# A change to a kernel

A Trainium2 kernel in raw Bass. Each change is traced through the code before it is run; then its result is given, and at the end why.

## The inputs

The reference program's inputs, by name, type and shape:

~~~text
L0_attn_x: float32 [1, 2048, 256]
L0_attn_W_qkv: float32 [256, 768]
L0_attn_W_o: float32 [256, 256]
L0_ffn_w_gate_up: float32 [2048, 256]
L0_ffn_w_proj: float32 [256, 1024]
L1_attn_Wq: float32 [256, 256]
L1_attn_bq: float32 [256]
L1_attn_Wk: float32 [256, 256]
L1_attn_bk: float32 [256]
L1_attn_Wv: float32 [256, 256]
L1_attn_bv: float32 [256]
L1_attn_Wo: float32 [256, 256]
L1_attn_bo: float32 [256]
L1_ffn_w_gate: float32 [256, 1024]
L1_ffn_w_up: float32 [256, 1024]
L1_ffn_w_down: float32 [1024, 256]
~~~

## The kernel

This version passes the check below. Parts that the changes do not touch are left out, as marked.

~~~python
from collections import namedtuple
from contextlib import ExitStack
import numpy as np
import concourse.bass as bass
from concourse import mybir
F32 = mybir.dt.float32
F32R = mybir.dt.float32r
BF16 = mybir.dt.bfloat16
ALU = mybir.AluOpType
ACT = mybir.ActivationFunctionType
AX = mybir.AxisListType
P = 128
TOK = 2048
D = 256
NT = TOK // P
BLK = 512
NB = TOK // BLK
TPB = BLK // P
KD = D // P
HEADS = 16
HD = D // HEADS
HID = 4 * D
# ... lines 23 to 25 left out
HG = 4
NG = HEADS // HG
VW = 32
NPAIR = HEADS // 2
HALF = P // 2
Q_PARTS = (0, 0, 1)
K_PARTS = (0, 1, 0)
SECS = len(Q_PARTS)
XROW = 2 * HD
MROWS = 3
# ... lines 36 to 38 left out
def ds(a, n):
    return bass.ds(a, n)
def named(g, nc, prefix, names):
    sems = [nc.alloc_semaphore(name=f"{prefix}_{n}") for n in names.split()]
# ... lines 43 to 56 left out
def is_first(b):
    return isinstance(b, int) and b == 0
def is_last(b):
    return isinstance(b, int) and b == NB - 1
LN_SEMS = "stat aggr var rstd xn tr xhi xlo"
def dve_stats(e, g, s, b):
    for j in range(TPB):
        ins = e.bn_stats(g.stats[:, j, :], g.x[:, ds(b * TPB + j, 1), :].rearrange("p a d -> p (a d)"))
    ins.then_inc(s.stat, 1)
    e.wait_ge(s.stat, b + 1)
    e.tensor_copy(g.fence[:, 0:1], g.stats[:, 0, 0:1])
    for j in range(TPB):
        ins = e.bn_aggr(g.mv[:, j, :], g.stats[:, j, :])
    ins.then_inc(s.aggr, 1)
    e.wait_ge(s.aggr, b + 1)
    e.tensor_scalar(g.var[:, :], g.mv[:, :, 1], LN_EPS, None, ALU.add).then_inc(s.var, 1)
def dve_normalise(e, g, s, b):
    e.wait_ge(s.rstd, b + 1)
    if not is_first(b):
        e.wait_ge(s.tr, b)
    for j in range(TPB):
        ins = e.tensor_scalar(g.xn[:, j, :], g.x[:, ds(b * TPB + j, 1), :].rearrange("p a d -> p (a d)"),
                              g.mv[:, j, 0:1], g.rstd[:, j:j + 1], ALU.subtract, ALU.mult)
    ins.then_inc(s.xn, 1)
def dve_layernorm(e, g, s, b):
    dve_stats(e, g, s, b)
    dve_normalise(e, g, s, b)
def pool_rstd(e, g, s, b):
    e.wait_ge(s.var, b + 1)
    e.tensor_tensor(g.rstd[:, :], g.var[:, :], g.mhalf[:, :], ALU.pow).then_inc(s.rstd, 1)
def pe_transpose(e, g, s, b, src, bank=0):
    for k in range(KD):
# ... lines 89 to 102 stand in the diff
    with ExitStack() as ctx:
        s = named(g, nc, "set", "cst xin w0 w1 w2 wb ab sums sc big neg mag wh df done misc")
        raw = ctx.enter_context(nc.sbuf_tensor("set_raw", [P, NW], F32))
        wb = ctx.enter_context(nc.sbuf_tensor("set_wb", [P, NW], BF16))
        ab = ctx.enter_context(nc.sbuf_tensor("set_abs", [P, NW], BF16))
        ones = ctx.enter_context(nc.sbuf_tensor("set_ones", [P, P], BF16))
# ... lines 109 to 115 left out
        def _(e):
# ... lines 117 to 127 left out
        def _(e):
# ... lines 129 to 132 left out
            for c in range(n):
                cs = slice(c * C, (c + 1) * C)
                e.wait_ge(s.wh, c + 1)
                e.tensor_tensor(what[:, c % SL, :], what[:, c % SL, :], wb[:, cs], ALU.subtract).then_inc(s.df, 1)
                e.wait_ge(s.df, c + 1)
                e.tensor_tensor(g.wt[:, cs], wb[:, cs], what[:, c % SL, :], ALU.add).then_inc(s.done, 1)
            e.wait_ge(s.done, n)
        @block.scalar
        def _(e):
            for c in range(n):
# ... lines 143 to 145 left out
                e.activation(wb[:, c * C:(c + 1) * C], raw[:, c * C:(c + 1) * C], ACT.Copy).then_inc(s.wb, 1)
# ... lines 147 to 149 left out
        def _(e):
# ... lines 151 to 158 left out
        def _(e):
            e.wait_ge(s.cst, 16)
            e.tensor_copy(g.identb[:, :], g.ident[:, :])
            e.tensor_copy(ones[:, :], g.cst[:, P + BLK:2 * P + BLK]).then_inc(s.cst, 1)
            for c in range(n):
                cs = slice(c * C, (c + 1) * C)
                h = c % SL
                e.wait_ge(s.sums, c + 1)
                e.tensor_scalar(sc[:, cs], g.ps[:, c % 4, :], 1.0 / GROUP, 1e-8, ALU.mult, ALU.max).then_inc(s.sc, 1)
                if c >= SL:
                    e.wait_ge(s.done, c - SL + 1)
                e.tensor_scalar(what[:, h, :], wb[:, cs], 0.0, 2.0, ALU.is_gt, ALU.mult).then_inc(s.neg, 1)
                e.wait_ge(s.sc, c + 1)
                e.scalar_tensor_tensor(out=mag[:, h, :], in0=sc[:, cs], scalar=257.0 / 512.0, in1=ab[:, cs],
                                       op0=ALU.mult, op1=ALU.is_lt).then_inc(s.big, 1)
                e.wait_ge(s.big, c + 1)
                e.tensor_tensor(mag[:, h, :], mag[:, h, :], sc[:, cs], ALU.mult).then_inc(s.mag, 1)
                e.wait_ge(s.mag, c + 1)
                e.wait_ge(s.neg, c + 1)
                e.scalar_tensor_tensor(out=what[:, h, :], in0=what[:, h, :], scalar=-1.0, in1=mag[:, h, :],
                                       op0=ALU.add, op1=ALU.mult).then_inc(s.wh, 1)
# ... lines 180 to 182 left out
def split_phase(nc, g, name, splits, loads=(), small=()):
    with ExitStack() as ctx:
        s = named(g, nc, name, "w hi lo sm")
        C = 1024
        block = ctx.enter_context(nc.Block())
        def pieces():
# ... lines 189 to 193 left out
        def _(e):
            fetch(e, s.w, loads)
            for dst, src in small:
                e.dma_start(dst, src).then_inc(s.sm, 16)
            if small:
                e.wait_ge(s.sm, 16 * len(small))
        @block.scalar
        def _(e):
            for i, c, m in pieces():
                if loads and i == len(splits) - len(loads) and c == 0:
                    e.wait_ge(s.w, 16 * len(loads))
                raw, hi, _ = splits[i]
                e.activation(hi[:, c:c + m], raw[:, c:c + m], ACT.Copy).then_inc(s.hi, 1)
        @block.vector
        def _(e):
            for q, (i, c, m) in enumerate(pieces()):
                raw, hi, lo = splits[i]
                e.wait_ge(s.hi, q + 1)
                e.tensor_tensor(lo[:, c:c + m], raw[:, c:c + m], hi[:, c:c + m].bitcast(F32), ALU.subtract).then_inc(s.lo, 1)
            e.wait_ge(s.lo, q + 1)
def ffn_phase(nc, g, name, ternary, out=None, ahead=()):
# ... lines 215 to 217 left out
    with ExitStack() as ctx:
        s = named(g, nc, name, names)
        def sb(n, shape, dt):
            return ctx.enter_context(nc.sbuf_tensor(f"{name}_{n}", shape, dt))
        g.xh, g.xl = sb("xh", [P, KD, BLK], F32R), sb("xl", [P, KD, BLK], F32R)
# ... lines 223 to 244 left out
        xp, hp = [g.xh, g.xl], [hh, hl]
        block = ctx.enter_context(nc.Block())
        @block.tensor
        def _(e):
            def gate_up(b, c):
# ... lines 250 to 255 left out
                for half in range(2):
                    col = half * HID + c * P
                    for k in range(KD):
                        if c == 0 and half == 0:
                            e.wait_ge(s.xlo, b * KD + k + 1)
                        for q, (w, x) in enumerate(terms):
                            ins = e.matmul(g.ps[:, slots[c] + half, :], w_up[w][:, k, col:col + P], xp[x][:, k, :],
                                           start=k == 0 and q == 0, stop=k == KD - 1 and q == len(terms) - 1)
                ins.then_inc(s.gu, 1)
            def down(b, u, tiles=range(TPB)):
# ... lines 266 to 268 left out
                for j in tiles:
                    todo = [(i, w, x) for i in range(GCH) for w, x in terms]
                    for q, (i, w, x) in enumerate(todo):
                        ins = e.matmul(g.ps[:, 6 + j // 2, (j % 2) * D:(j % 2 + 1) * D], hp[x][:, u, i, j * P:(j + 1) * P],
# ... lines 273 to 276 left out
            def squares(b):
                e.wait_ge(s.sqc, b * NCH + NCH)
                for j in range(TPB):
                    for u in range(2):
                        ins = e.matmul(g.ps[:, 4, j:j + 1], ssq[:, u, j * P:(j + 1) * P], g.one_col[:, :],
                                       start=j == 0 and u == 0, stop=u == 1, skip_group_check=True)
                ins.then_inc(s.sqs, 1)
            def transposes(b):
                e.wait_ge(s.xn, b + 1)
                if not is_first(b):
                    if ternary and not (isinstance(b, int) and b == 1):
                        e.wait_ge(s.ms, b - 1)
                    if not ternary:
                        e.wait_ge(s.mul, b * NCH - 3)
                pe_transpose(e, g, s, b, lambda j, k: g.xn[:, j, k * P:(k + 1) * P], TB)
# ... lines 292 to 317 left out
        def _(e):
# ... lines 319 to 365 left out
        def _(e):
# ... lines 367 to 377 left out
            PAIRS = [(0, 1), (0, 2), (0, 3), (1, 2), (1, 3), (2, 3)]
            def choose(b, u, i):
                un = b * 2 + u
                if i == 0:
                    e.wait_ge(s.abs, b * NCH + u * GCH + GCH)
                if i < 2:
                    for q in range(3 * i, 3 * i + 3):
                        ins = e.tensor_tensor(win[:, q, :], ab[:, u, PAIRS[q][0], :], ab[:, u, PAIRS[q][1], :], ALU.is_ge)
# ... lines 386 to 392 left out
                else:
                    e.wait_ge(s.sum, un + 1)
# ... lines 395 to 397 left out
                    e.tensor_tensor(rank[:, 3, :], rank[:, 3, :], win[:, 5, :], ALU.add).then_inc(s.rank, 1)
                    e.wait_ge(s.rank, un + 1)
                    for m, (bound, op) in enumerate([(1.5, ALU.is_gt), (0.5, ALU.is_gt), (-0.5, ALU.is_gt), (1.5, ALU.is_lt)]):
                        e.scalar_tensor_tensor(out=ab[:, u, m, :], in0=rank[:, m, :], scalar=bound, in1=h32[:, u, m, :],
                                               op0=op, op1=ALU.mult).then_inc(s.keep, 1)
            def mean_squares(b):
                e.wait_ge(s.sqs, b + 1)
                e.tensor_scalar(ms[:, :], g.ps[:, 4, 0:TPB], 4.0 / HID, 4.0 * RMS_EPS, ALU.mult, ALU.add).then_inc(s.ms, 1)
            def residual(b):
# ... lines 407 to 409 left out
                for j in range(TPB):
                    xt = g.x[:, ds(b * TPB + j, 1), :].rearrange("p a d -> p (a d)")
                    ins = e.scalar_tensor_tensor(out=xt, in0=g.ps[:, 6 + j // 2, (j % 2) * D:(j % 2 + 1) * D],
                                                 scalar=inv[:, j:j + 1] if ternary else 0.5, in1=xt, op0=ALU.mult, op1=ALU.add)
                ins.then_inc(s.res, 1)
# ... lines 415 to 452 left out
        def _(e):
            def lo(b, c):
                e.wait_ge(s.hhi, b * NCH + c + 1)
                e.tensor_tensor(hl[:, c // GCH, c % GCH, :], hs[:, c // GCH, c % GCH, :],
                                hh[:, c // GCH, c % GCH, :].bitcast(F32), ALU.subtract).then_inc(s.hlo, 1)
            def sum_squares(b, u):
                for i in range(1, GCH):
                    n = b * NCH + u * GCH + i
                    e.wait_ge(s.sq, n + 1)
                    if i == 1:
                        if u == 0 and not is_first(b):
                            e.wait_ge(s.sqs, b)
                        e.tensor_tensor(ssq[:, u, :], sq[:, 0, :], sq[:, 1, :], ALU.add).then_inc(s.sqc, 2)
                    else:
                        e.wait_ge(s.sqc, n)
                        e.tensor_tensor(ssq[:, u, :], ssq[:, u, :], sq[:, i % 2, :], ALU.add).then_inc(s.sqc, 1)
# ... lines 469 to 492 left out
        if out is not None:
            @block.sync
            def _(e):
                for b in range(NB):
                    e.wait_ge(s.res, b + 1)
                    e.dma_start(out.rearrange("(t p) d -> p t d", p=P)[:, b * TPB:(b + 1) * TPB, :],
                                g.x[:, b * TPB:(b + 1) * TPB, :]).then_inc(s.out, 16)
                e.wait_ge(s.out, 16 * NB)
        else:
            @block.sync
# ... lines 503 to 525 stand in the diff
    cp = [s.cp0, s.cp1, s.cp2, s.cp3, s.cp4, s.cp5]
    def section(sec):
# ... lines 528 to 536 stand in the diff
        def body(b):
            for m in range(NM):
                if rope and not (is_first(b) and m < 2):
                    e.wait_ge(s.za, 2 * (b * NM + m - 1))
                if not rope and not is_first(b):
                    e.wait_ge(s.r1, (b - 1) * NM + m + 1)
                for swapped in range(2 if rope else 1):
                    col = swapped * 3 * D + m * P
                    bank = 2 + 2 * (m % 2) + swapped if rope else 2 + m
                    for k in range(KD):
# ... lines 547 to 573 stand in the diff
            body(b)
    def scalar(e):
        def body(b):
            for m in range(NM):
                if rope:
                    e.wait_ge(s.zc, b * NM + m + 1)
                else:
# ... lines 581 to 640 stand in the diff
        e.memset(g.v[:, :, :, HD:HD + 1], 1.0).then_inc(s.vinit, 1)
        def body(b):
            if not is_last(b):
# ... lines 644 to 687 stand in the diff
    def parts_stored(e):
        for n in range(NM * NB - NS, NM * NB):
            e.wait_ge(cp[slot(n // NM, n % NM)], stored(n // NM, n % NM))
    def keys_loaded(e, b):
# ... lines 692 to 705 stand in the diff
        s = named(g, nc, name, names)
        def sb(n, shape, dt, c=ctx):
# ... lines 708 to 722 stand in the diff
        SB, OB = 3, 7
        QLOAD = (2 * SECS + 2) * 16
        STEPS = [(qb, hg) for qb in range(NB) for hg in range(NG)]
        NS = len(STEPS)
        first = [0]
        mbase = [0]
        for qb, _ in STEPS:
            first.append(first[-1] + TPB * (qb + 1))
            mbase.append(mbase[-1] + HG // 2 * TPB * (qb + 1))
# ... lines 732 to 737 stand in the diff
        def maxima_place(st):
            return max(0, 2 * (first[st] - LEAD))
        def row_place(st):
            return maxima_place(st) + 2
        def out_place(st):
            return 2 * first[st + 1] + LAG + 1
        def due(p):
            for st in range(NS):
                end = maxima_place(st)
                if p < end:
                    begin = maxima_place(st - 1)
                    return mbase[st] + -(-(mbase[st + 1] - mbase[st]) * (p - begin) // (end - begin))
            return mbase[NS]
        def max_item(k):
            st = max(i for i in range(NS) if mbase[i] <= k)
            qb = STEPS[st][0]
            p, rest = divmod(k - mbase[st], TPB * (qb + 1))
            t, c = divmod(rest, qb + 1)
            return st, qb, p, t, c, BLK if c < qb else (t + 1) * P
        def rows_of(h):
            return slice(h % 2 * HALF, h % 2 * HALF + g.krows)
        def key_tile(st, u):
            qb = STEPS[st][0]
            return (TPB * qb + u, u * P) if u < TPB else (u - TPB, 0)
        def pv_halves(off):
            w = BLK - off
# ... lines 764 to 786 stand in the diff
                if k == mbase[st]:
                    if qb == 0:
                        e.wait_ge(s.qrest if hg else s.ql, QLOAD)
                    else:
# ... lines 791 to 797 stand in the diff
                    for m in range(2 if c == qb else 0):
                        e.matmul(g.ps[:, bank + x, w - P:w], g.tri[half, (2 + m) * P:(3 + m) * P],
                                 g.tri[half, m * P:(m + 1) * P], start=m == 0, stop=False, skip_group_check=True)
                for x in range(2):
                    e.matmul(g.ps[:, bank + x, 0:w], qt[rows_of(x), pair, t * P:(t + 1) * P],
# ... lines 803 to 809 stand in the diff
                hp = STEPS[st][1] * HG // 2 + half
                if u == 0 and half == 0:
                    e.wait_ge(s.cdma, 32 * (st + 1))
                for x in range(2):
                    i = 4 * un + 2 * half + x
# ... lines 815 to 820 stand in the diff
                    e.matmul(g.ps[:, i % SB, off:BLK], g.kt[rows_of(x), hp, kt * P:(kt + 1) * P],
                             qt[rows_of(x), hp, off:BLK], start=u >= TPB, stop=True,
                             skip_group_check=u < TPB).then_inc(s.st, 1)
            def values(un, half):
                st, u = where(un)
                kt, off = key_tile(st, u)
                tiles = first[st + 1] - first[st]
                cols = pv_halves(off)[half]
                if half == 0:
                    e.wait_ge(s.ex, 4 * un + 4)
                    if u == 0 and st:
                        e.wait_ge(s.ose, st)
                if cols is None:
                    return
                lo, hi = cols
                for h in range(HG):
                    ins = e.matmul(g.ps[h * VW:h * VW + HD + 1, OB, lo:hi], g.v[:, kt, STEPS[st][1] * HG + h, :],
                                   pr[:, un % PB, h, lo:hi], start=u == 0 and half == 0, stop=u == tiles - 1,
                                   skip_group_check=True)
                if hi == BLK:
                    ins.then_inc(s.pv, 1)
            def maxima_rows(st):
                e.wait_ge(s.cfin, st + 1)
                psb = g.ps[:, open_slot(), :].bitcast(BF16)
                for t in range(TPB):
                    ins = e.transpose(psb[0:MROWS * HG, t * P:(t + 1) * P], crow[:, t, :], g.identb[:, :])
                ins.then_inc(s.ct, 1)
                close_slot(s.ctc, st + 1)
            def output(st):
                nonlocal read
                e.wait_ge(s.ose, st + 1)
                bank = open_slot()
                for t in range(TPB):
                    ins = e.transpose(g.ps[:, bank, t * P:(t + 1) * P], osb[:, t * P:(t + 1) * P], g.ident[:, :])
# ... lines 855 to 866 stand in the diff
                    if p == row_place(st):
                        maxima_rows(st)
# ... lines 869 to 889 stand in the diff
            def finish_maxima(st):
                qb = STEPS[st][0]
                e.wait_ge(s.mx, read)
                if st:
                    e.wait_ge(s.cfin, st)
# ... lines 895 to 902 stand in the diff
                po = g.ps[:, slot_bank(ring), :].rearrange("p (t h w) -> p t h w", t=TPB, h=HG)
                e.reciprocal(rinv[:, :, :], po[:, :, :, HD]).then_inc(s.ri, 1)
                e.wait_ge(s.ri, st + 1)
                yv = g.y[:, st * TPB:(st + 1) * TPB, :].rearrange("p t (h d) -> p t h d", h=HG)
                e.tensor_tensor(yv, po[:, :, :, 0:HD], rinv[:, :, :].unsqueeze(3).broadcast_to([P, TPB, HG, HD]),
# ... lines 908 to 916 stand in the diff
                for st in range(1, NS):
                    if p == row_place(st):
                        ring += 1
                for st in range(NS - 1):
                    if p == out_place(st):
                        normalise(st)
            normalise(NS - 1)
            e.wait_ge(s.mx, read)
        @block.gpsimd
        def _(e):
            kv.gpsimd(e)
            cr = crow[:, :, :].rearrange("p t (r a h) -> p a h r t", r=2, a=MROWS)
            whole, rest = [t[:, :, :].rearrange("p (h r) t -> p h r t", r=2) for t in (cneg, crem)]
            for st in range(NS):
# ... lines 931 to 933 left out
                e.tensor_copy(cr[:, 0], whole).then_inc(s.cp, 1)
                e.wait_ge(s.cp, 3 * st + 1)
                e.tensor_tensor(rest, whole, cr[:, 0], ALU.subtract).then_inc(s.cp, 1)
                e.wait_ge(s.cp, 3 * st + 2)
                e.tensor_copy(cr[:, 1], rest).then_inc(s.cp, 1)
                e.wait_ge(s.cp, 3 * st + 3)
                e.tensor_tensor(cr[:, 2], rest, cr[:, 1], ALU.subtract).then_inc(s.cfin, 1)
# ... lines 941 to 947 stand in the diff
                    e.wait_ge(s.cdma, 32 * st)
                psb = g.ps[:, bank, :].bitcast(BF16)
                e.activation(ctt[:, :], psb[0:MROWS * HG, 0:BLK], ACT.Copy).then_inc(s.ctc, 1)
            def exps(un, half):
                st, u = where(un)
                off = key_tile(st, u)[1]
                for x in range(2):
                    h = 2 * half + x
                    i = 4 * un + h
# ... lines 957 to 963 stand in the diff
            def copy_out(st):
                e.wait_ge(s.pv, first[st + 1])
                if st:
# ... lines 967 to 973 stand in the diff
                ring += due(p + 1) - due(p)
                for st in range(1, NS):
                    if p == row_place(st):
                        rows(st, slot_bank(ring))
                        ring += 1
                for st in range(NS - 1):
                    if p == out_place(st):
                        ring += 1
                    if p == 2 * first[st + 1] + LAG - 1:
                        copy_out(st)
            copy_out(NS - 1)
        @block.sync
        def _(e):
            def load_q(qb, hg, n, loaded):
                pairs, toks = slice(hg // 2, (hg + n) // 2), slice(qb * BLK, (qb + 1) * BLK)
                for sec in range(SECS):
                    src = a["qk_scratch"][Q_PARTS[sec], 0, hg * HD:(hg + n) * HD, toks].rearrange("(h r d) t -> r d h t", r=2, d=HD)
                    for r in range(2):
                        row = r * HALF + sec * HD + (sec == 2) * (g.bias_rows + MROWS)
                        e.dma_start(qt[row:row + HD, pairs, :].bitcast(F32), src[r]).then_inc(loaded, 16)
                for r in range(2):
                    e.dma_start(qt[r * HALF + XROW:r * HALF + mrow + MROWS, pairs, :].bitcast(F32),
                                qx[:, hg:hg + n, toks].rearrange("x (h r) t -> r x h t", r=2)[r]).then_inc(loaded, 16)
            def rows(st):
                hg = STEPS[st][1]
                e.wait_ge(s.ctc, st + 1)
                for r in range(2):
                    e.dma_start(qt[r * HALF + mrow:r * HALF + mrow + MROWS, hg * HG // 2:(hg + 1) * HG // 2, :].bitcast(F32),
                                ctt[r * MROWS * HG // 2:(r + 1) * MROWS * HG // 2, :].bitcast(F32)).then_inc(s.cdma, 16)
            def first_queries(e, rest):
                if rest:
                    load_q(0, HG, HEADS - HG, s.qrest)
                else:
                    kv.queries_stored(e, 0)
# ... lines 1008 to 1017 stand in the diff
                    if st == 1:
                        e.wait_ge(s.qrest, QLOAD)
                    kv.queries_stored(e, qb + 1)
                    load_q(qb + 1, hg * HG, HG, s.ql)
            e.wait_ge(s.cdma, 32 * NS)
def project_phase(nc, g, name, bias, loads=()):
    with ExitStack() as ctx:
        s = named(g, nc, name, "tr xhi xlo o res" + (" w0 w1 whi wlo" if loads else ""))
        def sb(n, shape, dt):
            return ctx.enter_context(nc.sbuf_tensor(f"{name}_{n}", shape, dt))
        yh, yl = sb("yh", [P, 2, KD, BLK], F32R), sb("yl", [P, 2, KD, BLK], F32R)
        wo = [t[:, :].rearrange("p (k n) -> p k n", k=KD) for t in (g.wo_h, g.wo_l)]
        yp = [yh, yl]
        C = 1024
        splits = [(loads[0][2], g.wgu_h, g.wgu_l), (loads[1][2], g.wdn_h, g.wdn_l)] if loads else []
# ... lines 1033 to 1035 left out
        def _(e):
            yv = g.y[:, :, :].rearrange("p (b a t) c -> p b a t c", b=NB, a=NG)
            def transposes(b):
                if b >= 2:
                    e.wait_ge(s.xlo, (b - 1) * KD)
                for a in range(NG):
                    k, r = a // (NG // KD), a % (NG // KD) * HG * HD
                    for j in range(TPB):
                        ins = e.matmul(g.ps[r:r + HG * HD, 2 * (b % 2) + k, j * P:(j + 1) * P], yv[:, b, a, j, :],
                                       g.ident[:, :], start=True, stop=True)
                ins.then_inc(s.tr, 1)
            def project(b):
                e.wait_ge(s.xlo, b * KD + KD)
                for j in range(TPB):
# ... lines 1050 to 1052 left out
                    for q, (k, w, x) in enumerate(todo):
                        ins = e.matmul(g.ps[:, 4 + j, 0:D], yp[x][:, b % 2, k, j * P:(j + 1) * P], wo[w][:, k, :],
                                       start=q == 0, stop=not bias and q == len(todo) - 1)
                    if bias:
                        ins = e.matmul(g.ps[:, 4 + j, 0:D], g.one_row[:, :], g.brow[:, D:2 * D], start=False, stop=True)
                    ins.then_inc(s.o, 1)
# ... lines 1059 to 1064 left out
        def _(e):
            for b in range(NB):
# ... lines 1067 to 1069 left out
                for k in range(KD):
                    e.activation(yh[:, b % 2, k, :], g.ps[:, 2 * (b % 2) + k, :], ACT.Copy).then_inc(s.xhi, 1)
                if loads and b >= 2:
                    e.wait_ge((s.w0, s.w1)[b - 2], 16)
                    for i, cut in cuts:
                        if i == b - 2:
                            raw, hi, _ = splits[i]
                            e.activation(hi[:, cut], raw[:, cut], ACT.Copy).then_inc(s.whi, 1)
        @block.gpsimd
        def _(e):
            for q, (i, cut) in enumerate(cuts):
                raw, hi, lo = splits[i]
                e.wait_ge(s.whi, q + 1)
                e.tensor_tensor(lo[:, cut], raw[:, cut], hi[:, cut].bitcast(F32), ALU.subtract).then_inc(s.wlo, 1)
            if cuts:
                e.wait_ge(s.wlo, len(cuts))
        @block.vector
        def _(e):
            def low_parts(b):
                for k in range(KD):
                    e.wait_ge(s.xhi, b * KD + k + 1)
                    e.tensor_tensor(yl[:, b % 2, k, :], g.ps[:, 2 * (b % 2) + k, :], yh[:, b % 2, k, :].bitcast(F32),
                                    ALU.subtract).then_inc(s.xlo, 1)
            low_parts(0)
            for b in range(NB):
                if b < NB - 1:
                    low_parts(b + 1)
                for j in range(TPB):
                    e.wait_ge(s.o, b * TPB + j + 1)
                    xt = g.x[:, b * TPB + j, :]
                    e.tensor_tensor(xt, g.ps[:, 4 + j, 0:D], xt, ALU.add).then_inc(s.res, 1)
            e.wait_ge(s.res, NB * TPB)
        @block.sync
        def _(e):
# ... lines 1104 to 1108 left out
def build(nc, a, out):
    with ExitStack() as ctx:
        def sb(n, shape, dt, c=ctx):
            return c.enter_context(nc.sbuf_tensor(n, shape, dt))
        g = Shared()
        g.sems = []
        g.ps = ctx.enter_context(nc.psum_tensor("psum", [P, 8, 512], F32))
# ... lines 1116 to 1137 left out
                g.bqk, g.brow = sb("bqk", [P, 8], F32, c), sb("brow", [1, 2 * D], F32, c)
# ... lines 1139 to 1170 left out
def shape_constants():
# ... lines 1172 to 1196 left out
    rope = np.stack([np.tile(np.cos(angle).T, (P // HD, 1)), np.tile((np.sin(angle) * sign).T, (P // HD, 1))])
    return {"consts": consts, "tri": tri.astype(bf), "in_kx": kx, "in_qx_alibi": qx,
            "in_qx_rope": np.zeros((MROWS, HEADS, TOK), f32), "rope": rope.astype(f32)}
def kernel(**inputs):
# ... lines 1201 to 1225 left out
    a["qk_scratch"] = nc.dram_tensor("qk_scratch", (2, 2, D, TOK), F32, kind="Internal").ap()
# ... lines 1227 to 1232 left out
~~~

## The check

Each version is built for the chip and then run in the instruction-level simulator with its race detector on. The run must end, and the outputs must be finite and agree with the reference within bounds. A version can fail by a data race, a semaphore race, a deadlock, NaN or inf, wrong values, a read of memory that it has not written, or a refusal by the build. The simulator fills memory that was never written with NaN and refuses most reads of bytes that still belong to an earlier tile.

## Change 1, to the kernel above

~~~diff
--- before.py
+++ after.py
@@ -89,14 +89,16 @@
         for j in range(TPB):
             ins = e.transpose(g.ps[:, bank + k, j * P:(j + 1) * P], src(j, k), g.ident[:, :])
     ins.then_inc(s.tr, 1)
-def act_hi(e, g, s, b, bank=0):
+def act_hi(e, g, s, b, bank=0, half=None):
     e.wait_ge(s.tr, b + 1)
+    xh = g.xh if half is None else g.xh[:, half]
     for k in range(KD):
-        e.activation(g.xh[:, k, :], g.ps[:, bank + k, :], ACT.Copy).then_inc(s.xhi, 1)
-def dve_lo(e, g, s, b, bank=0):
+        e.activation(xh[:, k, :], g.ps[:, bank + k, :], ACT.Copy).then_inc(s.xhi, 1)
+def dve_lo(e, g, s, b, bank=0, half=None):
+    xh, xl = (g.xh, g.xl) if half is None else (g.xh[:, half], g.xl[:, half])
     for k in range(KD):
         e.wait_ge(s.xhi, b * KD + k + 1)
-        e.tensor_tensor(g.xl[:, k, :], g.ps[:, bank + k, :], g.xh[:, k, :].bitcast(F32), ALU.subtract).then_inc(s.xlo, 1)
+        e.tensor_tensor(xl[:, k, :], g.ps[:, bank + k, :], xh[:, k, :].bitcast(F32), ALU.subtract).then_inc(s.xlo, 1)
 def setup_phase(nc, g, a):
     NW = KD * 2 * HID + NCH * D
     C = 512
@@ -503,23 +505,25 @@
             def _(e):
                 fetch(e, s.next, ahead)
                 e.wait_ge(s.next, 16 * len(ahead))
-Projections = namedtuple("Projections", "tensor scalar vector gpsimd sync queries_stored parts_stored keys_loaded "
-                         "banks_read")
+Projections = namedtuple("Projections", "tensor scalar vector gpsimd sync load_k queries_stored parts_stored keys_loaded "
+                         "pairs_read values_read")
 def projections(nc, g, name, rope, a, sb, splits, small):
+    NS = 6
     names = LN_SEMS + " sm whi wlo qk p0 r1 v vev vtab vinit cp0 cp1 cp2 cp3 cp4 cp5 kl" + (" za zc tab" if rope else "")
     s = named(g, nc, name, names)
     g.xn = sb("xn", [P, TPB, D], F32)
-    g.xh, g.xl = sb("xh", [P, KD, BLK], F32R), sb("xl", [P, KD, BLK], F32R)
+    g.xh, g.xl = sb("xh", [P, 2, KD, BLK], F32R), sb("xl", [P, 2, KD, BLK], F32R)
     n_w = KD * (5 if rope else 3) * D
     wqkv_h, wqkv_l = sb("w_h", [P, n_w], F32R), sb("w_l", [P, n_w], F32R)
     NM = 4
-    NS = 6 if rope else 5
-    parts = sb("parts", [P, NS, 2, BLK], F32R)
     C = 1024
     splits = [(splits[0], wqkv_h, wqkv_l), (splits[1], g.wo_h, g.wo_l)]
     pieces = [(i, c, min(C, raw.shape[1] - c)) for i, (raw, _, _) in enumerate(splits) for c in range(0, raw.shape[1], C)]
+    first_pieces = sum(1 for i, _, _ in pieces if i == 0)
     spare = g.y[:, :, :].rearrange("p a c -> p (a c)").rearrange("p (s n) -> p s n", n=BLK)
-    z, zb, cs = spare[:, 0:NM, :], spare[:, NM:NM + 2, :], spare[:, NM + 2:NM + 4, :]
+    own = sb("parts", [P, NS if rope else NS - 4, 2, BLK], F32R)
+    if rope:
+        z, zb, cs = spare[:, 0:2, :], spare[:, 2:4, :], spare[:, 4:8, :].rearrange("p (b t) n -> p b t n", b=2)
     wq = [t[:, :].rearrange("p (k n) -> p k n", k=KD) for t in (wqkv_h, wqkv_l)]
     xp = [g.xh, g.xl]
     terms = [(0, 0), (0, 1), (1, 0)]
@@ -528,9 +532,14 @@
         return sec * HD + (sec == 2) * (g.bias_rows + MROWS)
     def slot(b, m):
         return (b * NM + m) % NS
+    def parts(b, m):
+        q = slot(b, m)
+        if rope:
+            return own[:, q, :, :]
+        return own[:, q, :, :] if q < NS - 4 else spare[:, 2 * (q - NS + 4):2 * (q - NS + 5), :].bitcast(F32R)
     def stored(b, m):
         return 16 * ((b * NM + m) // NS + 1)
-    def tensor(e):
+    def tensor(e, first_products):
         def transposes(b):
             e.wait_ge(s.xn, b + 1)
             pe_transpose(e, g, s, b, lambda j, k: g.xn[:, j, k * P:(k + 1) * P])
@@ -547,27 +556,29 @@
                         if m == 0 and not swapped:
                             e.wait_ge(s.xlo, b * KD + k + 1)
                         for q, (w, x) in enumerate(terms):
-                            ins = e.matmul(g.ps[:, bank, :], wq[w][:, k, col:col + P], xp[x][:, k, :],
+                            ins = e.matmul(g.ps[:, bank, :], wq[w][:, k, col:col + P], xp[x][:, b % 2, k, :],
                                            start=k == 0 and q == 0, stop=k == KD - 1 and q == len(terms) - 1)
                 ins.then_inc(s.qk, 1)
-            if rope and not is_last(b):
-                transposes(b + 1)
+                if is_last(b):
+                    first_products(m)
+                elif m == 2:
+                    transposes(b + 1)
             if not is_first(b):
                 e.wait_ge(s.vev, 2 * b)
             for j in range(TPB):
                 dst = g.ps[:, 6 + j // 2, (j % 2) * D:(j % 2 + 1) * D]
                 todo = [(k, w, x) for k in range(KD) for w, x in terms]
                 for q, (k, w, x) in enumerate(todo):
-                    ins = e.matmul(dst, xp[x][:, k, j * P:(j + 1) * P], wq[w][:, k, 2 * D:3 * D],
+                    ins = e.matmul(dst, xp[x][:, b % 2, k, j * P:(j + 1) * P], wq[w][:, k, 2 * D:3 * D],
                                    start=q == 0, stop=not rope and q == len(todo) - 1)
                 if rope:
                     ins = e.matmul(dst, g.one_row[:, :], g.brow[:, 0:D], start=False, stop=True)
                 if j % 2:
                     ins.then_inc(s.v, 1)
-            if not rope and not is_last(b):
-                transposes(b + 1)
+                if is_last(b):
+                    first_products(NM + j)
         transposes(0)
-        e.wait_ge(s.wlo, len(pieces))
+        e.wait_ge(s.wlo, first_pieces)
         if small:
             e.wait_ge(s.sm, 16 * len(small))
         for b in range(NB):
@@ -581,60 +592,71 @@
                     e.wait_ge(s.qk, b * NM + m + 1)
                 if b * NM + m >= NS:
                     e.wait_ge(cp[slot(b, m)], stored(b, m) - 16)
-                e.activation(parts[:, slot(b, m), 0, :], z[:, m, :] if rope else g.ps[:, 2 + m, :], ACT.Copy).then_inc(s.p0, 1)
+                e.activation(parts(b, m)[:, 0, :], z[:, m % 2, :] if rope else g.ps[:, 2 + m, :], ACT.Copy).then_inc(s.p0, 1)
+                if m == 2 and not is_last(b):
+                    act_hi(e, g, s, b + 1, half=(b + 1) % 2)
             for v in range(2):
                 e.wait_ge(s.v, b * 2 + v + 1)
                 e.activation(g.v[:, b * TPB + 2 * v:b * TPB + 2 * v + 2, :, 0:HD],
                              g.ps[:, 6 + v, :].rearrange("p (j h d) -> p j h d", j=2, d=HD), ACT.Copy).then_inc(s.vev, 1)
-            if not is_last(b):
-                act_hi(e, g, s, b + 1)
         for i, c, m in pieces:
             raw, hi, _ = splits[i]
             e.activation(hi[:, c:c + m], raw[:, c:c + m], ACT.Copy).then_inc(s.whi, 1)
-        act_hi(e, g, s, 0)
+        act_hi(e, g, s, 0, half=0)
+        e.wait_ge(s.wlo, len(pieces))
         for b in range(NB):
             body(b)
-    def vector(e):
+    def vector(e, first_maxima):
         def rotate(b, m):
             n = b * NM + m
             slot = 2 + 2 * (m % 2)
             if m == 0:
                 e.wait_ge(s.tab, 32 * b + 32)
             e.wait_ge(s.qk, n + 1)
-            e.scalar_tensor_tensor(out=z[:, m, :], in0=g.ps[:, slot, :], scalar=g.bqk[:, m:m + 1], in1=cs[:, 0, :],
+            e.scalar_tensor_tensor(out=z[:, m % 2, :], in0=g.ps[:, slot, :], scalar=g.bqk[:, m:m + 1], in1=cs[:, b % 2, 0, :],
                                    op0=ALU.add, op1=ALU.mult).then_inc(s.za, 1)
             if not (is_first(b) and m < 2):
                 e.wait_ge(s.zc, n - 1)
             e.scalar_tensor_tensor(out=zb[:, m % 2, :], in0=g.ps[:, slot + 1, :], scalar=g.bqk[:, NM + m:NM + m + 1],
-                                   in1=cs[:, 1, :], op0=ALU.add, op1=ALU.mult).then_inc(s.za, 1)
+                                   in1=cs[:, b % 2, 1, :], op0=ALU.add, op1=ALU.mult).then_inc(s.za, 1)
         def remainder(b, m):
             e.wait_ge(s.p0, b * NM + m + 1)
-            e.tensor_tensor(parts[:, slot(b, m), 1, :], z[:, m, :] if rope else g.ps[:, 2 + m, :],
-                            parts[:, slot(b, m), 0, :].bitcast(F32), ALU.subtract).then_inc(s.r1, 1)
+            e.tensor_tensor(parts(b, m)[:, 1, :], z[:, m % 2, :] if rope else g.ps[:, 2 + m, :],
+                            parts(b, m)[:, 0, :].bitcast(F32), ALU.subtract).then_inc(s.r1, 1)
         def body(b):
-            if not is_last(b):
-                dve_stats(e, g, s, b + 1)
             for m in range(NM):
                 if rope:
                     rotate(b, m)
+                    if m == NM - 1 and not is_last(b):
+                        dve_lo(e, g, s, b + 1, half=(b + 1) % 2)
                     if m:
                         remainder(b, m - 1)
                 else:
                     remainder(b, m)
-                if not is_last(b) and m == 1:
+                    if m == 2 and not is_last(b):
+                        dve_lo(e, g, s, b + 1, half=(b + 1) % 2)
+                if not is_last(b) and m == 0:
                     dve_normalise(e, g, s, b + 1)
+                if is_last(b):
+                    first_maxima(m)
             if rope:
                 remainder(b, NM - 1)
-            if not is_last(b):
-                dve_lo(e, g, s, b + 1)
+            if b + 2 < NB:
+                dve_stats(e, g, s, b + 2)
+            if is_last(b):
+                for j in range(TPB):
+                    first_maxima(NM + j)
         dve_layernorm(e, g, s, 0)
         for q, (i, c, m) in enumerate(pieces):
             raw, hi, lo = splits[i]
             e.wait_ge(s.whi, q + 1)
             e.tensor_tensor(lo[:, c:c + m], raw[:, c:c + m], hi[:, c:c + m].bitcast(F32), ALU.subtract).then_inc(s.wlo, 1)
-        dve_lo(e, g, s, 0)
+        dve_lo(e, g, s, 0, half=0)
+        dve_stats(e, g, s, 1)
         if small:
             e.wait_ge(s.sm, 16 * len(small))
+        if rope:
+            e.wait_ge(s.wlo, len(pieces))
         for b in range(NB):
             body(b)
     def gpsimd(e):
@@ -644,44 +666,46 @@
                 pool_rstd(e, g, s, b + 1)
             for m in range(NM if rope else 0):
                 e.wait_ge(s.za, 2 * (b * NM + m + 1))
-                e.tensor_tensor(z[:, m, :], z[:, m, :], zb[:, m % 2, :], ALU.add).then_inc(s.zc, 1)
+                e.tensor_tensor(z[:, m % 2, :], z[:, m % 2, :], zb[:, m % 2, :], ALU.add).then_inc(s.zc, 1)
         pool_rstd(e, g, s, 0)
         for b in range(NB):
             body(b)
+    def load_k(e, b):
+        for c in range(NM // 2, NM):
+            e.wait_ge(cp[slot(b, c)], stored(b, c))
+        for sec in range(SECS):
+            src = a["qk_scratch"][K_PARTS[sec], 1, :, ds(b * BLK, BLK)].rearrange("(h r d) t -> r d h t", r=2, d=HD)
+            for r in range(2):
+                row = r * HALF + section(sec)
+                e.dma_start(g.kt[row:row + HD, :, ds(b * BLK, BLK)].bitcast(F32), src[r]).then_inc(s.kl, 16)
     def sync(e, first_queries):
         def tables(b):
             for t in range(2):
-                e.dma_start(cs[:, t, :], a["rope"][t, :, ds(b * BLK, BLK)]).then_inc(s.tab, 16)
-        def load_k(b):
-            for c in range(NM // 2, NM):
-                e.wait_ge(cp[slot(b, c)], stored(b, c))
-            for sec in range(SECS):
-                src = a["qk_scratch"][K_PARTS[sec], 1, :, ds(b * BLK, BLK)].rearrange("(h r d) t -> r d h t", r=2, d=HD)
-                for r in range(2):
-                    row = r * HALF + section(sec)
-                    e.dma_start(g.kt[row:row + HD, :, ds(b * BLK, BLK)].bitcast(F32), src[r]).then_inc(s.kl, 16)
+                e.dma_start(cs[:, b % 2, t, :], a["rope"][t, :, ds(b * BLK, BLK)]).then_inc(s.tab, 16)
         for dst, src in small:
             e.dma_start(dst, src).then_inc(s.sm, 16)
         if rope:
+            e.wait_ge(s.wlo, len(pieces))
             tables(0)
         for r in range(2):
             e.dma_start(g.kt[r * HALF + XROW:r * HALF + XROW + g.bias_rows + MROWS, :, :].bitcast(F32),
                         a["kx"][8 - g.bias_rows:].rearrange("x (h r) t -> r x h t", r=2)[r]).then_inc(s.vtab, 16)
         for b in range(NB):
+            if rope and b < NB - 1:
+                if b:
+                    e.wait_ge(s.za, 2 * NM * b)
+                    e.wait_ge(s.tab, 32 * (b + 1))
+                tables(b + 1)
             for m in range(NM):
-                if rope and m == NM - 1 and b < NB - 1:
-                    e.wait_ge(s.za, 2 * NM * (b + 1))
-                    tables(b + 1)
                 e.wait_ge(s.r1, b * NM + m + 1)
                 dst = a["qk_scratch"][:, m // 2, m % 2 * P:(m % 2 + 1) * P, b * BLK:(b + 1) * BLK]
-                e.dma_start(dst.rearrange("a p t -> p a t"), parts[:, slot(b, m), :, :].bitcast(F32)).then_inc(cp[slot(b, m)], 16)
-                if m == 0 and b:
-                    load_k(b - 1)
-                if m == 1 and b == NB - 2:
+                e.dma_start(dst.rearrange("a p t -> p a t"), parts(b, m).bitcast(F32)).then_inc(cp[slot(b, m)], 16)
+                if b == 1 and m == 0:
+                    load_k(e, 0)
+                if b == 1 and m == 3:
                     first_queries(e, 0)
-                if m == 1 and b == NB - 1:
+                if b == 2 and m == 1:
                     first_queries(e, 1)
-        load_k(NB - 1)
     def queries_stored(e, b):
         for m in range(NM // 2):
             e.wait_ge(cp[slot(b, m)], stored(b, m))
@@ -692,14 +716,16 @@
         if b == 0:
             e.wait_ge(s.vtab, 32)
         e.wait_ge(s.kl, 16 * 2 * SECS * (b + 1))
-    def banks_read(e):
+    def pairs_read(e):
         if rope:
             e.wait_ge(s.za, 2 * NM * NB)
         else:
             e.wait_ge(s.r1, NM * NB)
+    def values_read(e):
         e.wait_ge(s.vev, 2 * NB)
         e.wait_ge(s.vinit, 1)
-    return Projections(tensor, scalar, vector, gpsimd, sync, queries_stored, parts_stored, keys_loaded, banks_read)
+    return Projections(tensor, scalar, vector, gpsimd, sync, load_k, queries_stored, parts_stored, keys_loaded,
+                       pairs_read, values_read)
 def attention_phase(nc, g, name, rope, a, qx, splits, small):
     names = "ql qrest amm mx cfin cm cp ct ctc cdma st ex pv ose ot ri"
     with ExitStack() as ctx:
@@ -708,15 +734,15 @@
             return c.enter_context(nc.sbuf_tensor(f"{name}_{n}", shape, dt))
         qt = sb("qt", [P, NPAIR, BLK], F32R)
         g.v = sb("v", [P, NT, HEADS, HD + 1], F32)
-        with ExitStack() as before:
-            kv = projections(nc, g, f"{name}_kv", rope, a, lambda n, shape, dt: sb(f"kv_{n}", shape, dt, before), splits, small)
-        mrow = XROW + g.bias_rows
-        PB = 3
         mp = sb("maxima", [P, 2, HG, TPB, NB], F32)
         cneg = sb("cneg", [P, HG, TPB], F32)
         crem = sb("crem", [P, HG, TPB], F32)
         crow = sb("crow", [P, TPB, MROWS * HG], BF16)
         ctt = sb("ct", [MROWS * HG, BLK], F32R)
+        with ExitStack() as before:
+            kv = projections(nc, g, f"{name}_kv", rope, a, lambda n, shape, dt: sb(f"kv_{n}", shape, dt, before), splits, small)
+        mrow = XROW + g.bias_rows
+        PB = 3
         osb = sb("o", [P, BLK], F32)
         rinv = sb("rinv", [P, TPB, HG], F32)
         pr = sb("probs", [P, PB, HG, BLK], F32)
@@ -732,6 +758,8 @@
         UNITS = first[-1]
         LAG, LEAD = 3, 4
         PLACES = 2 * UNITS + LAG
+        AHEAD = (0, 0, 1, 1, 1, 1, 2, 2)
+        EARLY = mbase[1] + 2
         def where(unit):
             st = max(i for i in range(NS) if first[i] <= unit)
             return st, unit - first[st]
@@ -764,23 +792,27 @@
             return [(off, off + w // 2), (off + w // 2, BLK)] if w > 2 * P else [(off, BLK), None]
         def slot_bank(r):
             return SB + 2 * (r % 2)
+        def ahead(i):
+            return range(sum(AHEAD[:i]), sum(AHEAD[:i + 1]))
         block = ctx.enter_context(nc.Block())
         @block.tensor
         def _(e):
-            kv.tensor(e)
-            kv.banks_read(e)
             free = [None, None]
             ring = 0
             read = 0
             def open_slot():
                 if free[ring % 2] is not None:
                     e.wait_ge(*free[ring % 2])
+                elif ring:
+                    kv.values_read(e)
+                else:
+                    kv.pairs_read(e)
                 return slot_bank(ring)
             def close_slot(sem, value):
                 nonlocal ring
                 free[ring % 2] = (sem, value)
                 ring += 1
-            def max_products(k):
+            def max_products(k, bank=None):
                 nonlocal read
                 st, qb, p, t, c, w = max_item(k)
                 hg = STEPS[st][1]
@@ -791,7 +823,11 @@
                         e.wait_ge(s.ql, QLOAD * (NG * (qb - 1) + hg + 2))
                     if hg == 0:
                         kv.keys_loaded(e, qb)
-                bank = open_slot()
+                own = bank is None
+                if own:
+                    bank = open_slot()
+                elif k:
+                    e.wait_ge(s.mx, k)
                 pair = hg * HG // 2 + p
                 for x in range(2):
                     half = slice(x * HALF, (x + 1) * HALF)
@@ -803,7 +839,11 @@
                              g.kt[rows_of(x), pair, c * BLK:c * BLK + w], start=c < qb, stop=True,
                              skip_group_check=c == qb).then_inc(s.amm, 1)
                 read += 1
-                close_slot(s.mx, read)
+                if own:
+                    close_slot(s.mx, read)
+            def first_products(i):
+                for k in ahead(i):
+                    max_products(k, 0)
             def scores(un, half):
                 st, u = where(un)
                 kt, off = key_tile(st, u)
@@ -815,6 +855,8 @@
                     rows = slice(x * HALF, (x + 1) * HALF)
                     if i >= SB:
                         e.wait_ge(s.ex, i - SB + 1)
+                    elif i < 2:
+                        e.wait_ge(s.mx, mbase[1])
                     for c in range(2 if u < TPB else 0):
                         e.matmul(g.ps[:, i % SB, off:off + P], g.tri[rows, c * P:(c + 1) * P],
                                  g.tri[rows, (2 + c) * P:(3 + c) * P], start=c == 0, stop=False, skip_group_check=True)
@@ -855,12 +897,13 @@
                 ins.then_inc(s.ot, 1)
                 read += 1
                 close_slot(s.mx, read)
-            for k in range(due(0)):
+            kv.tensor(e, first_products)
+            for k in range(mbase[1], EARLY):
                 max_products(k)
             maxima_rows(0)
+            for k in range(EARLY, due(0)):
+                max_products(k)
             for p in range(PLACES):
-                if p < 2 * UNITS:
-                    scores(p // 2, p % 2)
                 for k in range(due(p), due(p + 1)):
                     max_products(k)
                 for st in range(1, NS):
@@ -869,21 +912,23 @@
                 for st in range(NS - 1):
                     if p == out_place(st):
                         output(st)
+                if p < 2 * UNITS:
+                    scores(p // 2, p % 2)
                 if p >= LAG:
                     values((p - LAG) // 2, (p - LAG) % 2)
             output(NS - 1)
         @block.vector
         def _(e):
-            kv.vector(e)
             ring = 0
             read = 0
-            def maxima(k):
+            def maxima(k, bank=None):
                 nonlocal ring, read
                 st, qb, p, t, c, w = max_item(k)
-                bank = slot_bank(ring)
+                if bank is None:
+                    bank = slot_bank(ring)
+                    ring += 1
                 e.wait_ge(s.amm, 2 * k + 2)
                 e.tensor_reduce(mp[:, st % 2, 2 * p:2 * p + 2, t, c], g.ps[:, bank:bank + 2, 0:w], AX.X, ALU.max).then_inc(s.mx, 1)
-                ring += 1
                 read += 1
                 if k + 1 == mbase[st + 1]:
                     finish_maxima(st)
@@ -895,8 +940,13 @@
                 e.tensor_reduce(cneg[:, :, :].rearrange("p h t -> p (h t)"),
                                 mp[:, st % 2, :, :, 0:qb + 1].rearrange("p h t c -> p (h t) c"), AX.X, ALU.max,
                                 negate=True).then_inc(s.cm, 1)
+            def first_maxima(i):
+                for k in ahead(i):
+                    maxima(k, 0)
             def normalise(st):
                 nonlocal ring, read
+                if st == 0:
+                    kv.parts_stored(e)
                 e.wait_ge(s.ot, st + 1)
                 if st == NS - 1:
                     e.wait_ge(s.mx, read)
@@ -908,9 +958,12 @@
                                 ALU.mult).then_inc(s.mx, 1)
                 ring += 1
                 read += 1
-            for k in range(due(0)):
+            kv.vector(e, first_maxima)
+            for k in range(mbase[1], EARLY):
                 maxima(k)
             ring += 1
+            for k in range(EARLY, due(0)):
+                maxima(k)
             for p in range(PLACES):
                 for k in range(due(p), due(p + 1)):
                     maxima(k)
@@ -941,7 +994,7 @@
         @block.scalar
         def _(e):
             kv.scalar(e)
-            ring = due(0)
+            ring = EARLY - mbase[1]
             def rows(st, bank):
                 e.wait_ge(s.ct, st + 1)
                 if st:
@@ -957,7 +1010,7 @@
                     e.wait_ge(s.st, i + 1)
                     if h == 0 and un >= PB:
                         e.wait_ge(s.pv, un - PB + 1)
-                    if h == 0 and un == 1:
+                    if h == 0 and un == 0:
                         kv.parts_stored(e)
                     e.activation(pr[:, un % PB, h, off:BLK], g.ps[:, i % SB, off:BLK], ACT.Exp,
                                  scale=HD ** -0.5).then_inc(s.ex, 1)
@@ -967,7 +1020,7 @@
                     e.wait_ge(s.ot, st)
                 e.activation(osb[:, :], g.ps[:, OB, :], ACT.Copy).then_inc(s.ose, 1)
             rows(0, slot_bank(ring))
-            ring += 1
+            ring = due(0) - mbase[1] + 1
             for p in range(PLACES):
                 if p < 2 * UNITS:
                     exps(p // 2, p % 2)
@@ -1008,10 +1061,13 @@
                     load_q(0, 0, HG, s.ql)
             kv.sync(e, first_queries)
             rows(0)
+            kv.load_k(e, 1)
             for st in range(NS):
                 qb, hg = STEPS[st]
                 if st < NS - 1:
                     rows(st + 1)
+                if st < NB - 2:
+                    kv.load_k(e, st + 2)
                 if qb < NB - 1:
                     e.wait_ge(s.st, 4 * first[st + 1])
                     e.wait_ge(s.ql, QLOAD * (st + 1))
~~~

### Trace

1. The diff in order:
- `act_hi`/`dve_lo` gain `half`, selecting one of two copies of `g.xh`/`g.xl`.
- Projections: six slots. Without rope, two lie in `own` and four in `g.y`. With rope, `z` has two slices, `zb` two, and `cs` has two halves, all in `g.y`.
- PE: transposes after m=2, `first_products` in the last block, and a shorter `wlo` wait.
- ACT/DVE: `act_hi`, `dve_lo`, `dve_stats` and `dve_normalise` move; `first_maxima` is added.
- SP: `tables` runs a block ahead. `load_k(0)` sits at b=1, the others after `kv.sync`. `first_queries` moves to (1,3) and (2,1).
- `banks_read` splits in two. `mp`, `cneg`, `crem`, `crow`, `ctt` are allocated outside `before`.
- Attention: `AHEAD`, `EARLY`, banks 0 and 1 for the first items, ring starts, scores after products, and `parts_stored` at un=0 and st=0.

2. Slots in `g.y`. It holds 16*256 = 4096 floats, or eight 512-slices. Without rope, q=2..5 maps to `spare[0:2]` .. `spare[6:8]`, which fits. With rope, 2+2+4 = 8. If raw weights stage in `g.y` (those lines are left out), ACT waits `wlo, len(pieces)` before its first part. DVE waits it before `rotate`, and SP before `tables(0)`. PE's `first_pieces` covers `wqkv`, the only weights it reads here.

3. Is `z[:, m % 2, :]` overwritten early? DVE issues rotate 0, rotate 1, remainder 0, rotate 2, remainder 1, rotate 3, remainder 2, remainder 3. Rotate 2 follows remainder 0, which waited `p0 >= 1`. ACT's `p0` waited `zc >= 1`, so the Pool add is done too. The remaining read is DVE's own earlier instruction on a strict FIFO queue. `zb` has its wait `zc, n - 1`. Across blocks, rotate(1,0) reuses z[0] after remainder(0,2). Closed.

4. Layernorm state. `dve_stats(1)` runs ahead, then normalise(b+1) at m=0, then stats(b+2) at the end of body b. `mv` is overwritten only after normalise(b+1). `var` is rewritten after DVE waited `rstd >= b+2`. Pool's next `rstd` waits on `var`, whose DVE instruction follows the normalise that read `rstd`. `xn` is rewritten after `tr >= b+1`.

5. Halves of xh/xl. Half (b+1)%2 was last read by block b-1. `act_hi(b+1)` waits `tr >= b+2`, from transposes issued after all PE work of b-1, and matmuls complete in program order. Banks 0/1 are rewritten by transposes(b+1) after PE waited `xlo` to 2b+2. Middle trip b=1: xlo 4, tr 3, half 0. Closed.

6. Cycle in a body? PE's m=3 sits behind transposes(b+1), needing xn from DVE m=0. DVE's `dve_lo(b+1)` after rotate 3 needs ACT after p0(2), which needs zc for m=2 and a store from six items back. None needs remainder 2. Without rope, remainder 2 comes first. No cycle.

7. First items. Sums of AHEAD give k=0 at i=2, 1 at 3, 2 at 4, 3 at 5, 4-5 at 6, 6-7 at 7: eight = mbase[1]. In block 3 PE has waited `xlo >= 8`, so banks 0/1 are free; k>=1 waits `mx, k`. Inputs: `load_k(0)` at (1,0) needs slots 2 and 3 at 16; `first_queries(0)` at (1,3) needs slots 0 and 1 at 16. Neither depends on block 3. Item 8 needs `qrest`, issued at (2,1). DVE takes the same items in the same order.

8. Slot counts. Items 8, 9 use rings 0, 1 (banks 3-4, 5-6); rows(0) uses ring 2 (bank 3). ACT starts at 10-8 = 2. due(0)=16, so six more items bring PE and DVE to 9; ACT sets 16-8+1 = 9. Ring 0 waits `pairs_read`. Ring 1 waits `values_read`, covering banks 6 and 7. Scores i=0,1 wait `mx >= 8`; bank 2 is behind `pairs_read`.

9. Does products before scores hang? Row slot st=1 is used at p=2; the same parity returns at p=4, when scores for p=2 and 3 are issued. The dense stretch has two items per place. At p=18 rows follow both items, then scores(18); p=19 waits `ctc`, which ACT reaches after exps at 18. `output` is at 2*first+4, and `copy_out` needs values at 2*first+2. Open.

10. Later keys: load_k(1) needs slots 0,1 at 32; load_k(2) slots 4,5 at 32; load_k(3) slots 2,3 at 48. Item 32 at p=16 needs kl 192 and ql 2*QLOAD. SP's st=0 trip needs ctc 2 and sixteen scores, done by p=7. Reachable.

11. Shared semaphores. `tables(0)` and, at b=0, `tables(1)` are issued with no wait between them, since `wait_ge(s.tab, ...)` is under `if b:`. Could DVE's `tab >= 32` be met by mixed increments? On the chip, yes: the Trainium skill, in its DMA page, warns that two DMAs in flight sharing one semaphore can pass early. Does the check object? The version before issued load_k(0), load_k(1), load_k(2) on `kl`, with no `kl` wait between them. PE waited `kl >= 96`, and it passed. That is the same shape: one issuing queue, one semaphore, an intermediate value. The two table loads have equal shapes in issue order. This stays the principal doubt; load_k(1)/load_k(2) share it.

12. Table reuse: `tables(b+1)` for b>=1 waits `za >= 8b`, the end of rotate on b-1, last user of that half.

13. Freed memory. `pr` lies over projection buffers. ACT now waits `parts_stored` at un=0; slots of n=10..15 are all six, at their last counts. DVE waits it before `rinv` and before y is overwritten at st=0. `cneg`, `mp` and the Pool buffers are now outside `before`, as early maxima require. PE's reads of weights precede the scores that release exp.

14. Space. Without rope the projection stack shrinks: +8192 for halves, -12288 for slots, plus about 2.8 KB moved out. With rope it grows by about 10.9 KB. Global allocations are left out, so the total cannot be formed.

15. Operands: `g.xh[:, half]` yields [P, KD, BLK]. DVE's two-bank reduce has one PSUM input; remainder still has at most one PSUM input. Nothing new is illegal.

16. Weighing: no certain fault is found. The riskiest new access is PE writing banks 0/1 during projections, closed by `e.wait_ge(s.xlo, b * KD + k + 1)` and `e.wait_ge(s.mx, k)`. The residual risks are the `tab` wait as a semaphore race, then unseen rope space. The forecast is a pass.

Verdict before the run: it passes the check (chance of passing: 70 in 100).

### Result

The version failed with a semaphore race.

~~~text
SemaphoreRace: DVE (I-17776) waits for semaphore $169 l1_att_kv_tab >= 32, which can be met by SP (I-20491) (incremented it to 16), SP (I-20492) (incremented it to 32) and also by SP (I-20495) (incremented it to 48), SP (I-20496) (incremented it to 64): on hardware the wait may pass after either.
~~~

## Trying a fix

Step 11 found this. SP's increments of `tab` to 48 and 64 are `tables(1)`; DVE's wait counts only 16 and 32, from `tables(0)`. The repair tried here orders each later batch after the counted increments, for `tables` and likewise for `load_k(2)` against `load_k(1)` on `kl`.

~~~diff
--- before.py
+++ after.py
@@ -672,4 +672,6 @@
             body(b)
     def load_k(e, b):
+        if b:
+            e.wait_ge(s.kl, 16 * 2 * SECS * b)
         for c in range(NM // 2, NM):
             e.wait_ge(cp[slot(b, c)], stored(b, c))
@@ -695,5 +697,5 @@
                 if b:
                     e.wait_ge(s.za, 2 * NM * b)
-                    e.wait_ge(s.tab, 32 * (b + 1))
+                e.wait_ge(s.tab, 32 * (b + 1))
                 tables(b + 1)
             for m in range(NM):
~~~

SP now sees `tab >= 32` before `tables(1)`, and `kl` at 96, 192 and 288 before `load_k(1)`, `load_k(2)` and `load_k(3)`. Each later increment is thus ordered after every counted one. The new waits need only DMAs that SP has already issued, so they add no cycle, and no buffer grows. The remaining risk is a fault later in the run, in the early products or the reused projection memory, that the first message hid. Chance of passing: 80 in 100.

The patched version failed with a data race.

~~~text
RaceCondition: Single-core race (core 0)
WRITE(y) without proper synchronization with prior op READ(y) which is DVE instruction #1134, but this WRITE is only synchronized with DVE instructions through #1127.
Prior Instruction I-17792 : DVE TensorTensor wait:S[l1_att_kv_p0]>=1 out=[dt.float32r@l1_att_kv_parts_set+512:[[6144, 128], [1, 512]]] in=[dt.float32@y_set:[[4096, 128], [1, 512]], dt.float32@l1_att_kv_parts_set:[[6144, 128], [1, 512]]] op=AluOpType.subtract  update:S[l1_att_kv_r1]++1
[cut]
~~~

### A second try, on top of the first

The first fault is gone: the run no longer stops at `tab`, and another fault now shows. The message is cut and does not print the writer. The prior op, DVE #1134, is `remainder(0, 0)` reading `z[0]` in y. Counting back gives two of rotate 1, four of `dve_normalise`, then rotate 0's second at #1127, the bound named. The likely writer is rotate(0, 2): its `qk >= 3` rests on PE's `za >= 2`, and `zc >= 1` comes after the write. `z[:, m % 2, :]` set this off; step 3 relied on queue order. Item n needs remainder n-2 complete, hence `r1 >= n - 1` before its first write. That wait also covers later blocks. `zb` has `zc`, and the other reused buffers have waits.

~~~diff
--- before.py
+++ after.py
@@ -614,4 +614,6 @@
                 e.wait_ge(s.tab, 32 * b + 32)
             e.wait_ge(s.qk, n + 1)
+            if not (is_first(b) and m < 2):
+                e.wait_ge(s.r1, n - 1)
             e.scalar_tensor_tensor(out=z[:, m % 2, :], in0=g.ps[:, slot, :], scalar=g.bqk[:, m:m + 1], in1=cs[:, b % 2, 0, :],
                                    op0=ALU.add, op1=ALU.mult).then_inc(s.za, 1)
~~~

Before rotate n, DVE has already issued remainder n-2, the one that raises `r1` to n-1, also across blocks, so the wait cannot hang. It orders DVE's read, and through `p0` and `zc` also ACT's read and Pool's add, before the overwrite. No count or buffer changes. What remains is a later fault so far hidden, in the early maxima or in `probs` over projection memory; the printed waits there appear complete. Chance of passing: 80 in 100.

The patched version passed the check.

The run confirms that the `tab` wait and the `r1` wait clear the two reported races; it was not run on a chip. The patch cures both. It gives up the overlap of `tables(0)` with `tables(1)`, and of `load_k(2)` and `load_k(3)` with the batch before each. No run tested the `kl` wait alone, and for `load_k(1)` it adds nothing, since `rows(0)` waits for `ctc`, which follows PE's first `kl` wait. The second fault's writer stays an inference.

## Why change 1 failed

The rule for `tab` is in the message and in the Trainium skill's DMA page: DMAs in flight that share a semaphore can fill each other's count. Each engine posts its own completion, so `rotate` on a chip could read stale `cs` rows. Before the change, `e.wait_ge(s.za, 2 * NM * (b + 1))` stood before `tables(b + 1)`, and at b=0 it implied that DVE had passed its wait.

The second fault has another rule: the check wants a write ordered after the completion of an earlier read, also when both are DVE instructions. Before the change each m had its own slice of `z`, so a slice came back a block later, and `qk` then rested on `xlo` from a `dve_lo` queued behind the old remainders. With two slices it comes back two items later, where `qk` shows only an earlier rotate complete. No run shows whether a chip would be harmed there.

The trace in hindsight. Step 11 went wrong. It found the pair, the skipped `if b:` waits and the warning on the chip, then argued "PE waited `kl >= 96`, and it passed. That is the same shape". A pass on another semaphore was taken as the checker's rule, and equal shapes in issue order as some protection; the DMA page says completion is not FIFO per issuing engine. Comparing the old and new guards of `tables(1)` would have shown that `za >= 8` was lost. Nor was the shape the same. Each earlier `load_k` after the first waited on `cp` for stores that SP had issued after the `load_k` before it, and nothing of that kind stood between `tables(0)` and `tables(1)`. Why the earlier `kl` waits drew no report is not settled by anything printed.

The same step named `load_k(1)`/`load_k(2)` as a second doubt. The patched version orders them with a `kl` wait.

Step 3 closed the reuse of `z` on "a strict FIFO queue", which the check does not take as ordering the overwrite after the completion of the earlier read. The first patched version failed on a DVE read of that buffer, and the `r1` wait alone was added before the pass, so the check needed it.

To carry over. When a change issues a DMA earlier on a shared semaphore, check on every trip, the first included, that the earlier load has landed, or that its consumer's wait has passed, before the next load is issued. A pass of a similar pattern elsewhere does not answer that. When a buffer loses slices, look for what orders each overwrite after the completion of the last read, also within one engine's queue. A wait on that read's semaphore does it, and so does a chain through another engine, as `xlo` and `qk` gave before the change.
